# A change to a kernel

A Trainium2 kernel in raw Bass. Each change is traced through the code before it is run; then its result is given, and at the end why.

## The inputs

From the reference program:

~~~python
kernel_name = 'mk_adaln_d2_jaxref_r8_f4f94f'
~~~

The reference program's inputs, by name, type and shape:

~~~text
L0_attn_hidden_states: float32 [8, 512, 128]
L0_attn_Wq: float32 [128, 1024]
L0_attn_Wk: float32 [128, 256]
L0_attn_Wv: float32 [128, 256]
L0_attn_Wo: float32 [1024, 128]
L0_ffn_gate_w: float32 [8, 128]
L0_ffn_w1: float32 [8, 128, 512]
L0_ffn_w2: float32 [8, 512, 128]
L0_c: float32 [8, 128]
L0_wmod: float32 [128, 768]
L1_attn_w_q: float32 [128, 128]
L1_attn_w_k: float32 [128, 128]
L1_attn_w_v: float32 [128, 128]
L1_attn_w_o: float32 [128, 128]
L1_attn_rel_emb: float32 [65, 8]
L1_ffn_W1: float32 [8, 128, 512]
L1_ffn_b1: float32 [8, 512]
L1_ffn_W2: float32 [8, 512, 128]
L1_ffn_b2: float32 [8, 128]
L1_ffn_Wr: float32 [128, 8]
L1_ffn_br: float32 [8]
L1_c: float32 [8, 128]
L1_wmod: float32 [128, 768]
~~~

## The kernel

This version passes the check below. Parts that the changes do not touch are left out, as marked.

~~~python
from contextlib import ExitStack
import concourse.bass as bass
import numpy as np
# ... lines 4 to 9 stand in the diff
P = 128
B, S, D = 8, 512, 128
NT = S // P
# ... lines 13 to 19 left out
GRP = 4
E, F = 8, 512
FC = F // P
CAP = 2 * S // E
HALF = 4
# ... lines 25 to 28 left out
NU = H0 // GRP * NT
AUX, CTX = 6, 7
BACKS = 4
PARTS_K, PARTS_Q = (0, 0, 1, 1, 0, 2), (0, 1, 0, 1, 2, 0)
ROWS = HD1 * len(PARTS_K)
# ... lines 34 to 39 stand in the diff
        self.engine, self.seen = engine, {}
    def wait_ge(self, sem, value):
        if value > self.seen.get(sem.name, 0):
            self.engine.wait_ge(sem, value)
            self.seen[sem.name] = value
# ... lines 45 to 47 left out
    def mark(self, ins):
        self.n += 1
        ins.then_inc(self.sem, 1)
    def wait(self):
        self.waits.wait_ge(self.sem, self.n)
class Step:
    def __init__(self, kind, **of):
        self.kind = kind
        self.of = of
        self.aux = self.pool = self.n = None
# ... lines 58 to 60 left out
    def __init__(self, aux=0, pool=0):
        self.steps, self.aux, self.pool, self.count = [], aux, pool, {}
    def add(self, kind, aux=0, pool=0, **of):
        s = Step(kind, **of)
        s.aux, s.n = self.aux, self.count.get(kind, 0)
        self.aux += aux
        self.pool += pool
        s.pool = self.pool
        self.count[kind] = s.n + 1
        self.steps.append(s)
        return s
# ... lines 72 to 81 left out
def shape_constants():
# ... lines 83 to 85 left out
    out = {
# ... lines 87 to 90 left out
        "chunk_mask": (p[None, :] % CH == p[:, None] // HD1).astype(np.float32),
        "iota": np.tile(np.arange(P, dtype=np.float32), (P, 1)),
        "iota_col": p[:, None].astype(np.float32),
    }
# ... lines 95 to 100 stand in the diff
    return out
def band_index():
    i = np.arange(CH)[:, None]
    e = np.arange(BAND_W)[None, :] - BAND_E0
    return np.clip(e - i, -RMAX, 0) + RMAX
def build(nc, t, out):
    ctx = ExitStack()
    with ctx:
        def sb(name, shape, dt=F32):
            return ctx.enter_context(nc.sbuf_tensor(name, shape, dt))
        def semaphore(name):
            return ctx.enter_context(nc.semaphore(name))
        psum = ctx.enter_context(nc.psum_tensor("psum", [P, 8, BANK], F32))
        xT = sb("xT", [P, B * S])
        ffw = sb("ffw", [P, 2 * E * F])
        w1 = ffw[:, 0:E * F].rearrange("p (e f) -> p e f", e=E)
        w2 = ffw[:, E * F:2 * E * F].rearrange("p (e c d) -> p e c d", e=E, c=FC)
        arena = sb("arena", [P, ARENA])
        ident = sb("ident", [P, P])
        ident_bf = sb("ident_bf", [P, P], BF16)
        neg_ident = sb("neg_ident", [P, P], BF16)
        ones_bf = sb("ones_bf", [P, P], BF16)
# ... lines 123 to 125 left out
        mod = sb("mod", [P, 2, 6, B])
# ... lines 127 to 132 left out
        hT = sb("hT", [P, 2, S])
# ... lines 134 to 149 left out
        def carve(shape, restart=False):
            if restart:
                Arena.at = 0
            n = int(np.prod(shape))
            a = arena[:, Arena.at:Arena.at + n]
            Arena.at += n
            assert Arena.at <= ARENA, Arena.at
            names = "abcd"[:len(shape)]
            if len(shape) == 1:
                return a
            return a.rearrange(f"p ({' '.join(names)}) -> p {' '.join(names)}",
                               **{k: v for k, v in zip(names, shape)})
# ... lines 162 to 182 left out
        Arena.at = attention_at
# ... lines 184 to 196 left out
        Arena.at = tables_at
# ... lines 198 to 210 left out
        Arena.at = back_at
# ... lines 212 to 225 left out
        sc, gt, eq1, cum1, ex, rw0, rw1, top = (
            small[:, 2 * E + k * NT * E:2 * E + (k + 1) * NT * E].rearrange("p (n e) -> p n e", n=NT)
# ... lines 228 to 241 stand in the diff
            tok = xn1 if L else xn[:, b * NT:(b + 1) * NT, :]
            z = b % 2 if L else which == "f"
            return (tok, SC_A, SH_A, z) if which == "a" else (tok, SC_B, SH_B, z)
# ... lines 245 to 262 left out
        order = Order(pool=4)
        add = order.add
        st_of, centered, normed_h, tokened = {}, {}, {}, {}
        projected, rotated, value_of, out_of, routed, late_of = {}, {}, {}, {}, {}, {}
        cm_at, cm_counts = {}, {"v": 0, "a": 0}
# ... lines 268 to 274 stand in the diff
                L, what, b, i, z = (p[k] for k in ("L", "what", "b", "i", "z"))
# ... lines 276 to 297 left out
        def norm(L, which, b):
            normed_h[L, which, b] = add("norm", aux=1, L=L, which=which, b=b)
# ... lines 300 to 383 left out
        def spread_steps(side, steps, first, last):
            for k, f in enumerate(steps):
                side.setdefault(first + k * (last - first + 1) // len(steps), []).append(f)
# ... lines 387 to 393 left out
        side = {-1: first + [all_x, lambda: add("constant_parts", pool=3)]}
# ... lines 395 to 474 left out
        def qmask(a):
            qmask_of[a] = add("qmask", pool=GRP, a=a)
        def back1(b):
            back1_of[b] = add("back1", aux=1, b=b)
# ... lines 479 to 486 stand in the diff
                B * NU: [lambda: back1(B - 1), lambda: finish1(B - 1)]}
# ... lines 488 to 493 left out
        for a in range(2, B * NG):
            n = NT * (a - 2) + 2
            side.setdefault(n, []).append(lambda a=a: qmask(a))
# ... lines 497 to 532 stand in the diff
        v_constants = [s for s in order.steps if s.kind == "v_constants"][0]
# ... lines 534 to 547 stand in the diff
        aux_full, aux_drained, pool_done, dve_chain = (
            semaphore(n) for n in ("aux_full", "aux_drained", "pool_done", "dve_chain"))
        x_full, x_loaded, moments_ready, normed, rot_a, swapped, key_rest = (
            semaphore(n) for n in ("x_full", "x_loaded", "moments_ready", "normed", "rot_a", "swapped", "key_rest"))
        scored, colmax_dve, colmax_act, diag_ready, shifted, prob_ready, ctx_full, ctx_drained, recip, folded = (
            semaphore(n) for n in ("scored", "colmax_dve", "colmax_act", "diag_ready", "shifted", "prob_ready",
                                   "ctx_full", "ctx_drained", "recip", "folded"))
        colmax_ready = {"v": colmax_dve, "a": colmax_act}
        r_shift, r_exp, router_done, e_shift, e_exp, rw_ready = (
            semaphore(n) for n in ("r_shift", "r_exp", "router_done", "e_shift", "e_exp", "rw_ready"))
        split_cast, parts_cast, onehot_ready, gathered, xin_done, gate_full, gate_done = (
            semaphore(n) for n in ("split_cast", "parts_cast", "onehot_ready", "gathered", "xin_done", "gate_full",
                                   "gate_done"))
# ... lines 561 to 569 stand in the diff
            eng.wait_ge(meet, 5 * (s.n + 1))
        def stack_value(b):
            return 16 * 6 * (b // 2 + 1)
        def drained(s):
            return s.aux + 1
# ... lines 575 to 585 left out
        with nc.Block() as block:
            @block.sync
            def _(sp):
# ... lines 589 to 598 left out
                sp.dma_start(rope0, t["rope0"]).then_inc(d_w0, 16)
                sp.dma_start(wq, t["Wq"]).then_inc(d_w0, 16)
                sp.dma_start(wv, t["Wv"]).then_inc(d_w0, 16)
                sp.dma_start(causal_f, t["causal"]).then_inc(d_x, 16)
                sp.dma_start(xn[:, NT:B * NT, :], x_tok[:, NT:B * NT, :]).then_inc(d_x, 16)
                wo_src = t["Wo"].rearrange("(m half a c p) d -> m half p c a d", m=KV0 // 2, half=2, a=2, c=2)
                for m in range(KV0 // 2):
                    for half in range(2):
                        for c in range(2):
# ... lines 608 to 613 stand in the diff
                        if s.n == 0:
                            sp.dma_start(iota, t["iota"]).then_inc(d_iota, 16)
                            sp.dma_start(iota_col, t["iota_col"]).then_inc(d_iota, 16)
                            sp.dma_start(w1, t["L0_w1"].rearrange("e d f -> d e f")).then_inc(d_ff0, 16)
                            sp.dma_start(w2, t["L0_w2"].rearrange("e (c p) d -> p e c d", p=P)).then_inc(d_ff0, 16)
                            for dst, src in ((wq1, "w_qT"), (wk1, "w_kT"), (wv1, "w_vT"), (wo1, "w_oT"),
                                             (fold, "fold"), (rope1, "rope1"), (band, "band"),
                                             (chunk_mask, "chunk_mask")):
# ... lines 622 to 636 stand in the diff
                        w.wait_ge(pool_done, s.pool)
                        if what == "query":
                            sp.dma_start(q_dram[b], qf).then_inc(d_qf, 16)
                        sp.dma_start(parts_dram[b, which], part[:, which, :, :]).then_inc(d_parts[what], 16)
                        w.wait_ge(d_parts[what], 16 * (b + 1))
                        if b < 2:
                            w.wait_ge(y_done, 2 * E)
                        else:
                            w.wait_ge(scored, UNITS + (b - 1) * NU)
                        for r, pp in enumerate(parts_of):
                            row = 64 * (b % 2) + HD1 * r
                            sp.dma_start(stack[row:row + HD1, :, :],
                                         parts_dram[b, which, :, pp, :].rearrange("(h d) s -> d h s", h=H1)).then_inc(
                                             d_stack[b % 2][what], 16)
                    elif s.kind == "qload":
                        a = s["a"]
                        b, g = divmod(a, NG)
                        if a >= 2:
                            w.wait_ge(pool_done, qmask_of[a - 2].pool)
# ... lines 656 to 665 stand in the diff
            def _(pe):
                w = Waits(pe)
                def mm(o, lhsT, rhs, start, stop=True):
                    return pe.matmul(o, lhsT, rhs, start=start, stop=stop, skip_group_check=True)
                w.wait_ge(silu_ready, 1)
                w.wait_ge(d_const, CONST)
# ... lines 672 to 690 left out
                for s in order.steps:
# ... lines 692 to 948 left out
                    elif k == "finish1":
                        w.wait_ge(aux_drained, max(s.aux, drained(back1_of[s["b"]])))
                        mm(psum[:, AUX, :], wo1, ctx1T, True).then_inc(aux_full, 1)
                    elif k == "router1":
                        b = s["b"]
                        w.wait_ge(d_router, 48)
                        w.wait_ge(aux_drained, max(s.aux, drained(normed_h[1, "f", b])))
                        for n in range(NT):
# ... lines 957 to 1013 stand in the diff
                w.wait_ge(d_const, CONST)
                act.activation(mod_e[:, :, :], modc[:, :, :], ACT.Exp, scale=-1.0).then_inc(mod_exp, 1)
                for s in order.steps:
# ... lines 1017 to 1019 left out
                    elif k == "xload":
                        b = s["b"]
                        w.wait_ge(x_full, b + 1)
                        act.copy(xT[:, b * S:(b + 1) * S], psum[:, b % 4, :]).then_inc(x_loaded, 1)
# ... lines 1024 to 1029 stand in the diff
                        _, sc_row, sh_row, z = tokens_of(L, s["which"], b)
                        w.wait_ge(mod_ready, 1)
                        w.wait_ge(aux_full, s.aux + 1)
                        act.activation(hT[:, z, :], psum[:, AUX, :], ACT.Identity, scale=mod[:, L, sc_row, b:b + 1],
                                       bias=mod[:, L, sh_row, b:b + 1]).then_inc(aux_drained, 1)
# ... lines 1035 to 1107 left out
                    elif k == "gather":
                        b = s["b"]
                        for q in range(2):
                            w.wait_ge(gathered, 2 * b + q + 1)
                            act.activation(xin[:, 4 * q:4 * q + 4, b, :],
                                           psum[:, 2 * (b % 2) + q, :].rearrange("p (x c) -> p x c", x=4),
                                           ACT.Identity, scale=mod[:, 0, SC_B, b:b + 1],
                                           bias=mod[:, 0, SH_B, b:b + 1]).then_inc(xin_done, 1)
                    elif k == "up0":
                        r = s["r"]
# ... lines 1118 to 1144 stand in the diff
                chain = Chain(w, dve_chain)
                dve.memset(ones_bf[:, :], 1.0)
                w.wait_ge(d_const, CONST)
# ... lines 1148 to 1175 left out
                for s in order.steps:
# ... lines 1177 to 1352 left out
                    elif k == "slots":
                        r = s["r"]
                        w.wait_ge(d_iota, 32)
                        w.wait_ge(backed, r - 3)
                        w.wait_ge(slots_full, r + 1)
                        dve.tensor_scalar(back[:, r % BACKS, :], psum[:, r % 4, :], iota_col[:, 0:1], None,
                                          ALU.is_equal).then_inc(back_ready, 1)
                    elif k == "back" and s["x"] == E - 1:
                        b = s["b"]
                        cols = slice(b * S, (b + 1) * S)
# ... lines 1363 to 1368 stand in the diff
                        dve.tensor_tensor(v_head[:, s["b"] % 2, :, 0:HD1],
                                          psum[:, AUX, :].rearrange("p (a d) -> p a d", d=HD1),
                                          rel0_row.unsqueeze(1).to_broadcast([P, NT * H1, HD1]),
# ... lines 1372 to 1397 left out
                    elif k == "router1":
# ... lines 1399 to 1422 left out
                        dve.tensor_tensor(ex, sc, top[:, :, 0:1].to_broadcast([P, NT, E]), ALU.subtract).then_inc(
                            e_shift, 1)
                    elif k == "weights1":
# ... lines 1426 to 1428 left out
                        chain.mark(dve.tensor_tensor(ex, ex, gt, ALU.mult))
                        chain.wait()
# ... lines 1431 to 1461 stand in the diff
                chain = Chain(w, pool_done)
# ... lines 1463 to 1471 left out
                for s in order.steps:
# ... lines 1473 to 1566 left out
                    elif k == "before_gather":
# ... lines 1568 to 1575 left out
                        chain.mark(pool.tensor_tensor(parts[z][:, 2, :], tok, parts[z][:, 1, :], ALU.subtract))
# ... lines 1577 to 1583 stand in the diff
    a = {k: np.ascontiguousarray(v) for k, v in inputs.items()}
    arrays = {
        "x": a["L0_attn_hidden_states"], "Wq": a["L0_attn_Wq"], "Wk": a["L0_attn_Wk"], "Wv": a["L0_attn_Wv"],
        "Wo": a["L0_attn_Wo"], "gateT": a["L0_ffn_gate_w"].T, "L0_w1": a["L0_ffn_w1"], "L0_w2": a["L0_ffn_w2"],
        "L0_cT": a["L0_c"].T, "L0_wmod": a["L0_wmod"], "L1_cT": a["L1_c"].T, "L1_wmod": a["L1_wmod"],
# ... lines 1589 to 1596 stand in the diff
    nc = bacc.Bacc("TRN2", target_bir_lowering=False, num_devices=1)
# ... lines 1598 to 1606 left out
~~~

## The check

Each version is built for the chip and then run in the instruction-level simulator with its race detector on. The run must end, and the outputs must be finite and agree with the reference within bounds. A version can fail by a data race, a semaphore race, a deadlock, NaN or inf, wrong values, a read of memory that it has not written, or a refusal by the build. The simulator fills memory that was never written with NaN and refuses most reads of bytes that still belong to an earlier tile.

## Change 1, to the kernel above

~~~diff
--- before.py
+++ after.py
@@ -4,6 +4,7 @@
 from concourse import mybir
 F32 = mybir.dt.float32
 BF16 = mybir.dt.bfloat16
+U32 = mybir.dt.uint32
 ALU = mybir.AluOpType
 ACT = mybir.ActivationFunctionType
 AX = mybir.AxisListType
@@ -34,6 +35,13 @@
 SH_A, SC_A, GA_A, SH_B, SC_B, GA_B = range(6)
 QUAD = 32
 TABLES1 = QUAD + 2 * S + 4 * D + BAND_W + (NCH + 2) * P + P + 1 + HD1
+SLOTS = 256
+TILES = 2 * B * S // SLOTS + E - 1
+TILES_OF = B * S // SLOTS
+ROW = D + 4
+PACK = 2 * F + FC + D
+PACKS, SENT = 3, 4
+TABLE2 = NT * E + 2 * NT + TILES_OF + TILES
 ARENA = 27360
 class Waits:
     def __init__(self, engine):
@@ -95,6 +103,16 @@
     fold = np.zeros((P, QUAD), np.float32)
     fold[p, p % HD1] = 1.0
     out["fold"] = fold
+    out["before"] = (p[:, None] < p[None, :]).astype(np.float32)
+    n = np.arange(NT)
+    out["table2"] = np.concatenate([
+        np.tile(np.arange(E) * B * S + 1, (P, NT)),
+        (np.arange(2)[:, None] * B * S + n[None, :] * P).reshape(1, -1) + p[:, None],
+        np.tile(np.arange(TILES_OF) * SLOTS, (P, 1)),
+        np.tile(np.arange(TILES), (P, 1))], 1).astype(np.float32)
+    empty = np.zeros((SLOTS, ROW), np.uint32)
+    empty[:, D] = 2 * B * S + np.arange(SLOTS)
+    out["empty"] = empty.view(np.float32)
     keep = np.ones((P, NT * E), np.float32)
     keep[:, 0::E] = 0.0
     out["keep"] = keep
@@ -228,14 +246,50 @@
             for k in range(1, 9))
         rw = [rw0, rw1]
         ngt = small[:, 2 * E + 9 * NT * E:2 * E + 9 * NT * E + NT]
-        hid1 = carve([2, FC, S], restart=True)
-        acc = carve([2, NT, D])
-        b1 = carve([E, FC])
-        b2 = carve([D])
-        rwT = carve([2, S])
-        out_tok = carve([2, NT, D])
+        class Left:
+            at = 0
+        def leave(shape):
+            n = int(np.prod(shape))
+            a = ffw[:, Left.at:Left.at + n]
+            Left.at += n
+            assert Left.at <= 2 * E * F
+            names = "abcd"[:len(shape)]
+            if len(shape) == 1:
+                return a
+            return a.rearrange(f"p ({' '.join(names)}) -> p {' '.join(names)}",
+                               **{k: v for k, v in zip(names, shape)})
+        x_tokens = leave([B, NT, D])
+        gain = leave([B, D])
+        sent_row = leave([2, 2, NT, ROW])
+        table2 = leave([TABLE2])
+        first_row = table2[:, 0:NT * E].rearrange("p (n e) -> p n e", n=NT)
+        token_row = table2[:, NT * E:NT * E + 2 * NT].rearrange("p (k n) -> p k n", k=2)
+        full_tiles = table2[0:1, NT * E + 2 * NT:NT * E + 2 * NT + TILES_OF]
+        tile_no = table2[0:1, NT * E + 2 * NT + TILES_OF:]
+        earlier_f = leave([P])
+        earlier = leave([P // 2]).bitcast(BF16)
+        mask_bf = leave([NT * E // 2]).bitcast(BF16)
+        rank_base = leave([B + 1, E])
+        dest = leave([2, 2, NT]).bitcast(U32)
+        place, is_high, low_w = (leave([NT, E]) for _ in range(3))
+        high, low = leave([NT]), leave([NT])
+        pack = carve([PACKS, PACK], restart=True)
+        got = carve([SENT, SLOTS // P, ROW])
+        got_T = carve([2, SLOTS])
+        hid1 = carve([2, FC, SLOTS])
+        y_sum = carve([2, SLOTS // P, D])
+        y_out = carve([SENT, SLOTS // P, D])
+        both = carve([B, 2, NT, D])
+        more = carve([E, TILES_OF])[0:1]
+        tiles_of, tiles_to = carve([E])[0:1], carve([E])[0:1]
+        passed = carve([TILES, E])[0:1]
+        tile_expert, tile_first, tile_unit = (carve([TILES])[0:1] for _ in range(3))
+        expert_no, unit_no = carve([TILES]).bitcast(U32)[0:1], carve([TILES]).bitcast(U32)[0:1]
         parts_dram = nc.dram_tensor("qk_parts", (B, 2, P, 3, S), BF16, kind="Internal").ap()
         q_dram = nc.dram_tensor("q_rotated", (B, P, S), F32, kind="Internal").ap()
+        sent = nc.dram_tensor("sent", ((E + 1) * B * S, ROW), F32, kind="Internal").ap()
+        sent_tiles = sent.rearrange("(u r) c -> u r c", r=SLOTS)
+        y_dram = nc.dram_tensor("y_rows", (2 * B * S + SLOTS, D), F32, kind="Internal").ap()
         out_v = out.rearrange("b (n p) d -> p (b n) d", p=P)
         x_tok = t["x"].rearrange("b (n p) d -> p (b n) d", p=P)
         def tokens_of(L, which, b):
@@ -268,7 +322,7 @@
         units = []
         turned = {"n": 0, "pending": [], "last": [None, None]}
         sel_at, split_at, parts_at, h1_made, value1_of, expanded, finished = {}, {}, {}, {}, {}, {}, {}
-        gm_of, turn_of, back1_of, qmask_of = {}, {}, {}, {}
+        gm_of, turn_of, back1_of, qmask_of, hrow_of, rank_of, gains_of = {}, {}, {}, {}, {}, {}, {}
         def finish_rotations():
             while turned["pending"]:
                 p = turned["pending"].pop(0)
@@ -479,8 +533,15 @@
         def finish1(b):
             finished[b] = add("finish1", aux=1, b=b)
         def route2(b):
+            def hrow():
+                hrow_of[b] = add("hrow", aux=1, b=b)
+            def rank():
+                rank_of[b] = add("rank", aux=1, b=b)
             return [lambda: tokens(1, "f", b), lambda: stat(1, "f", b), lambda: center(1, "f", b),
-                    lambda: norm(1, "f", b), lambda: add("router1", aux=1, b=b), lambda: add("weights1", b=b)]
+                    lambda: norm(1, "f", b), lambda: add("router1", aux=1, b=b), lambda: add("weights1", b=b),
+                    hrow, rank, lambda: add("send", b=b)]
+        def gains(half):
+            gains_of[half] = add("gains", aux=1, half=half)
         NG = H1 // GRP
         side = {-1: [lambda: qload(0), lambda: qload(1), lambda: value1(0), lambda: qmask(0), lambda: qload(2),
                      lambda: qmask(1), lambda: qload(3)],
@@ -497,36 +558,15 @@
         for a in range(NG, B * NG):
             n = max(NT * (a - 4) + 2, (a // NG - 1) * NU + 8)
             side.setdefault(n, []).append(lambda a=a: qload(a))
-        spread_steps(side, route2(0), (B - 1) * NU + 4, (B - 1) * NU + 11)
+        for b in range(B - 1):
+            spread_steps(side, route2(b), (b + 1) * NU + 6, (b + 1) * NU + 14)
+        side.setdefault(9, []).append(lambda: gains(0))
+        side.setdefault(11, []).append(lambda: gains(1))
         order1 = [(g, i, k0) for g in range(H1 // GRP) for i, k0 in ((1, 4), (3, 0), (0, 4), (2, 0))]
         attention(1, order1, side, lambda: None)
         barrier()
-        def before2(b):
-            return route2(b) + [lambda: add("weightsT", aux=1, b=b), lambda: add("bias2", aux=1, b=b)]
-        def after2(b):
-            return [lambda: add("residual2", aux=1, b=b), lambda: add("store", b=b)]
-        side = {}
-        for b in range(B):
-            if b + 1 < B:
-                for k, f in enumerate(before2(b + 1)):
-                    side.setdefault(b * E + k, []).append(f)
-                for k, f in enumerate(after2(b)):
-                    side.setdefault((b + 1) * E + 1 + 2 * k, []).append(f)
-        for f in before2(0)[6:]:
+        for f in route2(B - 1):
             f()
-        add("up1", r=0)
-        for r in range(B * E):
-            if r + 1 < B * E:
-                add("up1", r=r + 1)
-            for f in side.get(r, []):
-                f()
-            add("down1", r=r)
-        for f in after2(B - 1):
-            f()
-        bias_of = {s["b"]: s for s in order.steps if s.kind == "bias2"}
-        weightsT_of = {s["b"]: s for s in order.steps if s.kind == "weightsT"}
-        residual_of = {s["b"]: s for s in order.steps if s.kind == "residual2"}
-        router1_of = {s["b"]: s for s in order.steps if s.kind == "router1"}
         by_n = {u["n"]: u for u in units}
         UNITS = B * NU
         constants_of = [s for s in order.steps if s.kind == "constant_parts"]
@@ -534,14 +574,23 @@
         late_n = {s["u"]["n"]: s.n for s in order.steps if s.kind == "late"}
         POOL_KINDS = ("constant_parts", "stat", "project", "rotated", "late", "split_prob", "before_gather",
                       "v_constants", "qmask")
-        d_const, d_x0, d_x, d_w0, d_wo, d_ff0, d_w1, d_ff1, d_iota, d_w2, d_router = (
-            semaphore(n) for n in ("d_const", "d_x0", "d_x", "d_w0", "d_wo", "d_ff0", "d_w1", "d_ff1", "d_iota",
-                                   "d_w2", "d_router"))
+        d_const, d_x0, d_x, d_w0, d_wo, d_ff0, d_w1, d_iota, d_router, d_fill, d_table2 = (
+            semaphore(n) for n in ("d_const", "d_x0", "d_x", "d_w0", "d_wo", "d_ff0", "d_w1", "d_iota",
+                                   "d_router", "d_fill", "d_table2"))
         d_parts = {w: semaphore(f"d_parts_{w}") for w in ("key", "query")}
         d_qf = semaphore("d_qf")
         d_qraw = [semaphore(f"d_qraw{z}") for z in range(2)]
         d_stack = [{w: semaphore(f"d_stack_{w}{z}") for w in ("key", "query")} for z in range(2)]
         d_out = [semaphore(f"d_out{b}") for b in range(B)]
+        d_sent = [semaphore(f"d_sent{z}") for z in range(2)]
+        d_pack = [semaphore(f"d_pack{z}") for z in range(PACKS)]
+        d_got = [semaphore(f"d_got{z}") for z in range(SENT)]
+        d_y = [semaphore(f"d_y{z}") for z in range(SENT)]
+        d_both = [semaphore(f"d_both{b}") for b in range(B)]
+        tables_ready, row_ready, tiles_ready = (semaphore(n) for n in ("tables_ready", "row_ready", "tiles_ready"))
+        turn2_full, got_ready, up2_full, hid2_done, down2_full, y2_drained, y2_ready, both_added, out_ready = (
+            semaphore(n) for n in ("turn2_full", "got_ready", "up2_full", "hid2_done", "down2_full", "y2_drained",
+                                   "y2_ready", "both_added", "out_ready"))
         meet = semaphore("meet")
         mod_exp, silu_ready, mod_full, mod_ready, consts_ready = (
             semaphore(n) for n in ("mod_exp", "silu_ready", "mod_full", "mod_ready", "consts_ready"))
@@ -561,9 +610,8 @@
         up_full, hid_done, down_full, y_done, slots_full, back_ready, backed, x1_ready = (
             semaphore(n) for n in ("up_full", "hid_done", "down_full", "y_done", "slots_full", "back_ready", "backed",
                                    "x1_ready"))
-        band_ready, band_full, band_done, out_full, out_copied, slots_chosen = (
-            semaphore(n) for n in ("band_ready", "band_full", "band_done", "out_full", "out_copied",
-                                   "slots_chosen"))
+        band_ready, band_full, band_done, slots_chosen = (
+            semaphore(n) for n in ("band_ready", "band_full", "band_done", "slots_chosen"))
         CONST, W0, XREST, WO, W1 = 16 * 5, 16 * 5, 16 * 2, 16 * 9, 16 * 9
         def meet_all(eng, s):
             eng.drain().then_inc(meet, 1)
@@ -608,6 +656,9 @@
                             sp.dma_start(wo[half * HD0:(half + 1) * HD0, 4 * m + 2 * c:4 * m + 2 * c + 2, :],
                                          wo_src[m, half, :, c]).then_inc(d_wo, 16)
                 sp.dma_start(gate, t["gateT"]).then_inc(d_wo, 16)
+                for e in range(E + 1):
+                    sp.dma_start(sent_tiles[e * TILES_OF:(e + 1) * TILES_OF],
+                                 t["empty"].unsqueeze(0).to_broadcast([TILES_OF, SLOTS, ROW])).then_inc(d_fill, 16)
                 for s in order.steps:
                     if s.kind == "barrier":
                         meet_all(sp, s)
@@ -622,15 +673,12 @@
                                 sp.dma_start(dst, t[src]).then_inc(d_w1, 16)
                             sp.dma_start(rel0_row, t["rel_emb"][0:1, :].partition_broadcast(P)).then_inc(d_w1, 16)
                         elif s.n == 1:
-                            sp.dma_start(w1, t["L1_W1"].rearrange("e d f -> d e f")).then_inc(d_ff1, 16)
-                            sp.dma_start(w2, t["L1_W2"].rearrange("e (c p) d -> p e c d", p=P)).then_inc(d_ff1, 16)
+                            sp.dma_start(table2, t["table2"]).then_inc(d_table2, 16)
+                            sp.dma_start(earlier_f, t["before"]).then_inc(d_table2, 16)
                             sp.dma_start(wr, t["Wr"]).then_inc(d_router, 16)
                             sp.dma_start(keep, t["keep"]).then_inc(d_router, 16)
                             sp.dma_start(br_row, t["br"].rearrange("(a e) -> a e", a=1).partition_broadcast(P)).then_inc(
                                 d_router, 16)
-                        else:
-                            sp.dma_start(b1, t["b1"]).then_inc(d_w2, 16)
-                            sp.dma_start(b2[0:E, :], t["b2"]).then_inc(d_w2, 16)
                     elif s.kind == "rotated" and s["L"]:
                         b, what = s["b"], s["what"]
                         which, parts_of, stack = ((0, PARTS_K, k_st) if what == "key" else (1, PARTS_Q, q_st))
@@ -656,10 +704,39 @@
                         w.wait_ge(d_qf, 16 * (b + 1))
                         for h in range(GRP):
                             sp.dma_start(qraw[:, a % 2, h, :], q_repeated(b, GRP * g + h)).then_inc(d_qraw[a % 2], 16)
-                    elif s.kind == "store":
-                        b = s["b"]
-                        w.wait_ge(out_copied, b + 1)
-                        sp.dma_start(out_v[:, b * NT:(b + 1) * NT, :], out_tok[:, b % 2, :, :]).then_inc(d_out[b], 16)
+                def load_pack(t2):
+                    e = sp.value_load(expert_no[:, t2:t2 + 1], min_val=0, max_val=E)
+                    w.wait_ge(y2_drained, t2 - PACKS + 1)
+                    sp.dma_start(pack[:, t2 % PACKS, :], t["pack"][bass.ds(e, 1), :, :].rearrange("a p c -> p (a c)")
+                                 ).then_inc(d_pack[t2 % PACKS], 16)
+                def load_rows(t2):
+                    u = sp.value_load(unit_no[:, t2:t2 + 1], min_val=0, max_val=(E + 1) * TILES_OF - 1)
+                    w.wait_ge(d_y[t2 % SENT], 16 * SLOTS // P * (t2 // SENT))
+                    sp.dma_start(got[:, t2 % SENT, :, :],
+                                 sent_tiles[bass.ds(u, 1), :, :].rearrange("a (s p) c -> p (a s) c", p=P)).then_inc(
+                                     d_got[t2 % SENT], 16)
+                w.wait_ge(tiles_ready, 1)
+                for t2 in range(PACKS):
+                    load_pack(t2)
+                for z in range(2):
+                    w.wait_ge(d_sent[z], 16 * 2 * NT * B // 2)
+                load_rows(0)
+                load_rows(1)
+                for t2 in range(TILES):
+                    if t2 + 2 < TILES:
+                        load_rows(t2 + 2)
+                    if t2 and t2 + PACKS - 1 < TILES:
+                        load_pack(t2 + PACKS - 1)
+                for z in range(SENT):
+                    w.wait_ge(d_y[z], 16 * SLOTS // P * len(range(z, TILES, SENT)))
+                for b in range(B):
+                    for k in range(2):
+                        rows = slice((k * B + b) * S, (k * B + b + 1) * S)
+                        sp.dma_start(both[:, b, k, :, :], y_dram[rows, :].rearrange("(n p) d -> p n d", p=P)).then_inc(
+                            d_both[b], 16)
+                for b in range(B):
+                    w.wait_ge(out_ready, b + 1)
+                    sp.dma_start(out_v[:, b * NT:(b + 1) * NT, :], both[:, b, 0, :, :]).then_inc(d_out[b], 16)
                 for b in range(B):
                     sp.wait_ge(d_out[b], 16)
             @block.tensor
@@ -957,57 +1034,64 @@
                             ins = mm(psum[:, AUX, n * E:(n + 1) * E], hT[:, b % 2, n * P:(n + 1) * P], wr,
                                      start=(n == 0))
                         ins.then_inc(aux_full, 1)
-                    elif k == "weightsT":
-                        b = s["b"]
-                        w.wait_ge(rw_ready, b + 1)
+                    elif k == "gains":
+                        w.wait_ge(mod_ready, 1)
                         w.wait_ge(aux_drained, s.aux)
+                        for q in range(4):
+                            b = 4 * s["half"] + q
+                            ins = mm(psum[:, AUX, q * P:(q + 1) * P],
+                                     mod[:, 1, GA_B, b:b + 1].to_broadcast([P, P]), ident[:, :], start=(q == 0))
+                        ins.then_inc(aux_full, 1)
+                    elif k == "hrow":
+                        b = s["b"]
+                        w.wait_ge(aux_drained, max(s.aux, drained(normed_h[1, "f", b])))
                         for n in range(NT):
-                            ins = pe.transpose(psum[0:E, AUX, n * P:(n + 1) * P], rw[b % 2][:, n, :], ident[:, :])
+                            ins = pe.transpose(psum[:, AUX, n * P:(n + 1) * P], hT[:, b % 2, n * P:(n + 1) * P],
+                                               ident[:, :])
                         ins.then_inc(aux_full, 1)
-                    elif k == "bias2":
-                        b = s["b"]
-                        w.wait_ge(d_w2, 32)
-                        w.wait_ge(aux_drained, max(s.aux, drained(weightsT_of[b])))
-                        for n in range(NT):
-                            ins = mm(psum[:, AUX, n * P:(n + 1) * P], rwT[0:E, b % 2, n * P:(n + 1) * P], b2[0:E, :],
-                                     start=(n == 0))
+                    elif k == "rank":
+                        w.wait_ge(tables_ready, 1)
+                        w.wait_ge(rw_ready, s["b"] + 1)
+                        w.wait_ge(aux_drained, s.aux)
+                        mm(psum[:, AUX, 0:NT * E], earlier, mask_bf, start=True)
+                        for n in range(1, NT + 1):
+                            ins = mm(psum[:, AUX, n * E:(NT + 1) * E], ones_bf[:, :], mask_bf[:, 0:(NT + 1 - n) * E],
+                                     False)
                         ins.then_inc(aux_full, 1)
-                    elif k == "up1":
-                        r = s["r"]
-                        b, x = divmod(r, E)
-                        w.wait_ge(d_ff1, 32)
-                        w.wait_ge(aux_drained, drained(normed_h[1, "f", b]))
-                        for c in range(FC):
-                            if r:
-                                w.wait_ge(hid_done, 2 * E * FC + FC * (r - 1) + c + 1)
-                            mm(psum[:, c, :], w1[:, x, c * P:(c + 1) * P], hT[:, b % 2, :], True).then_inc(up_full, 1)
-                    elif k == "down1":
-                        r = s["r"]
-                        b, x = divmod(r, E)
-                        z, ky = r % 2, 4 + r % 2
-                        if r >= 2:
-                            w.wait_ge(y_done, 2 * E + r - 1)
-                        for n in range(NT):
-                            for c in range(FC):
-                                w.wait_ge(hid_done, 2 * E * FC + FC * r + c + 1)
-                                ins = mm(psum[:, ky, n * P:(n + 1) * P], hid1[:, z, c, n * P:(n + 1) * P],
-                                         w2[:, x, c, :], start=(n == 0 and c == 0), stop=(c == FC - 1))
-                        ins.then_inc(down_full, 1)
-                    elif k == "residual2":
-                        b = s["b"]
-                        w.wait_ge(y_done, 2 * E + E * (b + 1))
-                        w.wait_ge(aux_drained, s.aux)
-                        for n in range(NT):
-                            ins = pe.transpose(psum[:, AUX, n * P:(n + 1) * P], acc[:, b % 2, n, :], ident[:, :])
-                        ins.then_inc(aux_full, 1)
-                    elif k == "store":
-                        b = s["b"]
-                        w.wait_ge(aux_drained, drained(residual_of[b]))
-                        w.wait_ge(out_copied, b)
-                        for n in range(NT):
-                            ins = pe.transpose(psum[:, 7, n * P:(n + 1) * P],
-                                               xT[:, b * S + n * P:b * S + (n + 1) * P], ident[:, :])
-                        ins.then_inc(out_full, 1)
+                def turn2(t2):
+                    w.wait_ge(d_got[t2 % SENT], 16 * (t2 // SENT + 1))
+                    w.wait_ge(got_ready, t2 - 1)
+                    for h in range(SLOTS // P):
+                        ins = pe.transpose(psum[:, 4 + t2 % 2, h * P:(h + 1) * P], got[:, t2 % SENT, h, 0:D],
+                                           ident[:, :])
+                    ins.then_inc(turn2_full, 1)
+                def up2(t2):
+                    w.wait_ge(d_pack[t2 % PACKS], 16 * (t2 // PACKS + 1))
+                    w.wait_ge(got_ready, t2 + 1)
+                    for h in range(FC // 2):
+                        w.wait_ge(hid2_done, FC * (t2 - 2) + 2 * h + 2)
+                        for c in (2 * h, 2 * h + 1):
+                            ins = mm(psum[:, 2 * (t2 % 2) + h, c % 2 * SLOTS:(c % 2 + 1) * SLOTS],
+                                     pack[:, t2 % PACKS, c * P:(c + 1) * P], got_T[:, t2 % 2, :], c % 2 == 0)
+                        ins.then_inc(up2_full, 1)
+                def down2(t2):
+                    w.wait_ge(y2_drained, t2 - 1)
+                    for c in range(FC):
+                        w.wait_ge(hid2_done, FC * t2 + c + 1)
+                        for h in range(SLOTS // P):
+                            ins = mm(psum[:, 6 + t2 % 2, h * P:(h + 1) * P], hid1[:, t2 % 2, c, h * P:(h + 1) * P],
+                                     pack[:, t2 % PACKS, F + c * D:F + (c + 1) * D], start=(c + h == 0),
+                                     stop=(c == FC - 1))
+                    ins.then_inc(down2_full, 1)
+                turn2(0)
+                turn2(1)
+                up2(0)
+                for t2 in range(TILES):
+                    if t2 + 2 < TILES:
+                        turn2(t2 + 2)
+                    if t2 + 1 < TILES:
+                        up2(t2 + 1)
+                    down2(t2)
             @block.scalar
             def _(act):
                 w = Waits(act)
@@ -1024,6 +1108,8 @@
                     elif k == "tokens":
                         tok, _, _, _ = tokens_of(s["L"], s["which"], s["b"])
                         w.wait_ge(aux_full, s.aux + 1)
+                        if s["L"] and s["which"] == "f":
+                            act.copy(x_tokens[:, s["b"], :, :], psum[:, AUX, :].rearrange("p (n d) -> p n d", n=NT))
                         act.copy(tok, psum[:, AUX, :].rearrange("p (n d) -> p n d", n=NT)).then_inc(aux_drained, 1)
                     elif k == "norm":
                         L, b = s["L"], s["b"]
@@ -1118,27 +1204,29 @@
                         for c in range(FC):
                             w.wait_ge(up_full, FC * r + c + 1)
                             act.activation(hid0[:, r % 2, c, :], psum[:, c, :], ACT.Gelu).then_inc(hid_done, 1)
-                    elif k == "up1":
-                        r = s["r"]
-                        w.wait_ge(d_w2, 32)
-                        for c in range(FC):
-                            w.wait_ge(up_full, 2 * E * FC + FC * r + c + 1)
-                            act.activation(hid1[:, r % 2, c, :], psum[:, c, :], ACT.Gelu_apprx_tanh,
-                                           bias=b1[:, r % E, c:c + 1]).then_inc(hid_done, 1)
                     elif k == "router1":
                         w.wait_ge(e_shift, s["b"] + 1)
                         act.activation(ex, ex, ACT.Exp).then_inc(e_exp, 1)
-                    elif k == "bias2":
+                    elif k == "gains":
                         w.wait_ge(aux_full, s.aux + 1)
-                        act.copy(acc[:, s["b"] % 2, :, :],
-                                 psum[:, AUX, :].rearrange("p (n d) -> p n d", n=NT)).then_inc(aux_drained, 1)
-                    elif k == "store":
-                        b = s["b"]
-                        if b >= 2:
-                            w.wait_ge(d_out[b - 2], 16)
-                        w.wait_ge(out_full, b + 1)
-                        act.copy(out_tok[:, b % 2, :, :],
-                                 psum[:, 7, :].rearrange("p (n d) -> p n d", n=NT)).then_inc(out_copied, 1)
+                        act.copy(gain[:, 4 * s["half"]:4 * s["half"] + 4, :],
+                                 psum[:, AUX, :].rearrange("p (b d) -> p b d", b=4)).then_inc(aux_drained, 1)
+                    elif k == "hrow":
+                        b = s["b"]
+                        w.wait_ge(d_sent[b % 2], 16 * 2 * NT * (b // 2))
+                        w.wait_ge(aux_full, s.aux + 1)
+                        for h in range(2):
+                            ins = act.copy(sent_row[:, b % 2, h, :, 0:D],
+                                           psum[:, AUX, :].rearrange("p (n d) -> p n d", n=NT))
+                        ins.then_inc(aux_drained, 1)
+                for t2 in range(TILES):
+                    w.wait_ge(down2_full, t2 - 1)
+                    for c in range(FC):
+                        w.wait_ge(up2_full, FC // 2 * t2 + c // 2 + 1)
+                        act.activation(hid1[:, t2 % 2, c, :],
+                                       psum[:, 2 * (t2 % 2) + c // 2, c % 2 * SLOTS:(c % 2 + 1) * SLOTS],
+                                       ACT.Gelu_apprx_tanh, bias=pack[:, t2 % PACKS, 2 * F + c:2 * F + c + 1]
+                                       ).then_inc(hid2_done, 1)
             @block.vector
             def _(dve):
                 w = Waits(dve)
@@ -1363,6 +1451,10 @@
                         w.wait_ge(backed, E * (b + 1))
                         dve.scalar_tensor_tensor(xT[:, cols], psum[:, 4 + b % 2, :], mod[:, 0, GA_B, b:b + 1], xT[:, cols],
                                                  ALU.mult, ALU.add).then_inc(x1_ready, 1)
+                    elif k == "v_constants":
+                        w.wait_ge(d_table2, 32)
+                        dve.tensor_copy(earlier, earlier_f)
+                        dve.memset(rank_base[:, 0, :], 0.0).then_inc(tables_ready, 1)
                     elif k == "value1":
                         w.wait_ge(pool_done, v_constants.pool)
                         w.wait_ge(aux_full, s.aux + 1)
@@ -1431,31 +1523,106 @@
                         chain.mark(dve.tensor_reduce(ngt, ex, AX.X, ALU.add))
                         chain.wait()
                         chain.mark(dve.reciprocal(ngt, ngt))
+                        if b:
+                            w.wait_ge(aux_full, rank_of[b - 1].aux + 1)
+                        dve.tensor_copy(mask_bf, gt.rearrange("p n e -> p (n e)"))
                         chain.wait()
                         dve.tensor_tensor(rw[b % 2], ex, ngt.unsqueeze(2).to_broadcast([P, NT, E]), ALU.mult).then_inc(
                             rw_ready, 1)
-                    elif k == "weightsT":
+                    elif k == "rank":
+                        b = s["b"]
+                        z = b % 2
+                        def over_e(a):
+                            return a.unsqueeze(2).to_broadcast([P, NT, E])
+                        w.wait_ge(d_sent[z], 16 * 2 * NT * (b // 2))
+                        w.wait_ge(tables_ready, 1)
+                        if b:
+                            w.wait_ge(aux_drained, drained(rank_of[b - 1]))
                         w.wait_ge(aux_full, s.aux + 1)
-                        dve.tensor_copy(rwT[0:E, s["b"] % 2, :], psum[0:E, AUX, :]).then_inc(aux_drained, 1)
-                    elif k == "down1":
-                        r = s["r"]
-                        b, x = divmod(r, E)
-                        if x == 0:
-                            w.wait_ge(aux_drained, drained(bias_of[b]))
-                        else:
-                            w.wait_ge(y_done, 2 * E + r)
-                        w.wait_ge(down_full, 2 * E + r + 1)
-                        for n in range(NT):
-                            ins = dve.scalar_tensor_tensor(acc[:, b % 2, n, :], psum[:, 4 + r % 2, n * P:(n + 1) * P],
-                                                           rw[b % 2][:, n, x:x + 1], acc[:, b % 2, n, :],
-                                                           ALU.mult, ALU.add)
-                        ins.then_inc(y_done, 1)
-                    elif k == "residual2":
-                        b = s["b"]
-                        cols = slice(b * S, (b + 1) * S)
-                        w.wait_ge(aux_full, s.aux + 1)
-                        dve.scalar_tensor_tensor(xT[:, cols], psum[:, AUX, :], mod[:, 1, GA_B, b:b + 1], xT[:, cols],
-                                                 ALU.mult, ALU.add).then_inc(aux_drained, 1)
+                        chain.wait()
+                        chain.mark(dve.tensor_tensor(place, psum[:, AUX, 0:NT * E].rearrange("p (n e) -> p n e", n=NT),
+                                                     rank_base[:, b, :].unsqueeze(1).to_broadcast([P, NT, E]), ALU.add))
+                        dve.tensor_tensor(rank_base[:, b + 1, :], psum[:, AUX, NT * E:(NT + 1) * E],
+                                          rank_base[:, b, :], ALU.add).then_inc(aux_drained, 1)
+                        chain.wait()
+                        chain.mark(dve.tensor_tensor(place, place, first_row, ALU.add))
+                        chain.wait()
+                        chain.mark(dve.tensor_tensor(place, place, gt, ALU.mult))
+                        chain.wait()
+                        chain.mark(dve.tensor_reduce(high, place, AX.X, ALU.max))
+                        chain.mark(dve.tensor_reduce(low, place, AX.X, ALU.add))
+                        chain.wait()
+                        chain.mark(dve.tensor_tensor(is_high, place, over_e(high), ALU.is_equal))
+                        chain.mark(dve.tensor_tensor(low, low, high, ALU.subtract))
+                        chain.wait()
+                        chain.mark(dve.tensor_tensor(is_high, is_high, rw[z], ALU.mult))
+                        chain.mark(dve.tensor_scalar(dest[:, z, 0, :], high, -1.0, None, ALU.add))
+                        chain.mark(dve.tensor_scalar(dest[:, z, 1, :], low, -1.0, None, ALU.add))
+                        chain.wait()
+                        chain.mark(dve.tensor_tensor(low_w, rw[z], is_high, ALU.subtract))
+                        chain.mark(dve.tensor_reduce(sent_row[:, z, 0, :, D + 1], is_high, AX.X, ALU.add))
+                        chain.wait()
+                        chain.mark(dve.tensor_reduce(sent_row[:, z, 1, :, D + 1], low_w, AX.X, ALU.add))
+                        dve.tensor_scalar(sent_row[:, z, :, :, :].bitcast(U32)[:, :, :, D], token_row, float(b * S), None,
+                                          ALU.add).then_inc(row_ready, 1)
+                        if b == B - 1:
+                            w.wait_ge(aux_drained, drained(s))
+                            chain.mark(dve.tensor_tensor(
+                                more, rank_base[0:1, B, :].unsqueeze(2).to_broadcast([1, E, TILES_OF]),
+                                full_tiles.unsqueeze(1).to_broadcast([1, E, TILES_OF]), ALU.is_gt))
+                            chain.wait()
+                            chain.mark(dve.tensor_reduce(tiles_of, more, AX.X, ALU.add))
+                            chain.mark(dve.memset(passed[:, 0, :], 1.0))
+                            chain.wait()
+                            chain.mark(dve.tensor_tensor_scan(tiles_to, passed[:, 0, :], tiles_of, 0.0, ALU.mult,
+                                                              ALU.add))
+                            chain.wait()
+                            chain.mark(dve.tensor_tensor(
+                                passed, tile_no.unsqueeze(2).to_broadcast([1, TILES, E]),
+                                tiles_to.unsqueeze(1).to_broadcast([1, TILES, E]), ALU.is_ge))
+                            chain.wait()
+                            chain.mark(dve.tensor_reduce(tile_expert, passed, AX.X, ALU.add))
+                            chain.wait()
+                            chain.mark(dve.tensor_tensor(passed, passed,
+                                                         tiles_of.unsqueeze(1).to_broadcast([1, TILES, E]), ALU.mult))
+                            chain.mark(dve.tensor_copy(expert_no, tile_expert))
+                            chain.wait()
+                            chain.mark(dve.tensor_reduce(tile_first, passed, AX.X, ALU.add))
+                            chain.wait()
+                            chain.mark(dve.scalar_tensor_tensor(tile_unit, tile_expert, float(TILES_OF), tile_no,
+                                                                ALU.mult, ALU.add))
+                            chain.wait()
+                            dve.tensor_tensor(unit_no, tile_unit, tile_first, ALU.subtract).then_inc(tiles_ready, 1)
+                def rows_T(t2):
+                    w.wait_ge(turn2_full, t2 + 1)
+                    w.wait_ge(up2_full, FC // 2 * (t2 - 1))
+                    dve.tensor_copy(got_T[:, t2 % 2, :], psum[:, 4 + t2 % 2, 0:SLOTS]).then_inc(got_ready, 1)
+                rows_T(0)
+                rows_T(1)
+                for t2 in range(TILES):
+                    z = t2 % SENT
+                    if t2 + 2 < TILES:
+                        rows_T(t2 + 2)
+                    w.wait_ge(down2_full, t2 + 1)
+                    w.wait_ge(y2_ready, t2 - 1)
+                    dve.tensor_tensor(y_sum[:, t2 % 2, :, :],
+                                      psum[:, 6 + t2 % 2, 0:SLOTS].rearrange("p (s d) -> p s d", d=D),
+                                      pack[:, t2 % PACKS, 2 * F + FC:PACK].unsqueeze(1).to_broadcast(
+                                          [P, SLOTS // P, D]), ALU.add).then_inc(y2_drained, 1)
+                    w.wait_ge(y2_drained, t2 + 1)
+                    w.wait_ge(d_y[z], 16 * SLOTS // P * (t2 // SENT))
+                    for h in range(SLOTS // P):
+                        ins = dve.tensor_scalar(y_out[:, z, h, :], y_sum[:, t2 % 2, h, :], got[:, z, h, D + 1:D + 2],
+                                                None, ALU.mult)
+                    ins.then_inc(y2_ready, 1)
+                for b in range(B):
+                    w.wait_ge(aux_drained, drained(gains_of[b // 4]))
+                    w.wait_ge(both_added, b + 1)
+                    chain.mark(dve.tensor_tensor(both[:, b, 0, :, :], both[:, b, 0, :, :],
+                                                 gain[:, b, :].unsqueeze(1).to_broadcast([P, NT, D]), ALU.mult))
+                    chain.wait()
+                    dve.tensor_tensor(both[:, b, 0, :, :], both[:, b, 0, :, :], x_tokens[:, b, :, :],
+                                      ALU.add).then_inc(out_ready, 1)
             @block.gpsimd
             def _(pool):
                 w = Waits(pool)
@@ -1577,7 +1744,28 @@
                     elif k == "v_constants":
                         chain.wait()
                         chain.mark(pool.memset(v_head[:, :, :, :].rearrange("p a b c -> p (a b c)"), 1.0))
+                    elif k == "send":
+                        b = s["b"]
+                        w.wait_ge(d_fill, 16 * (E + 1))
+                        w.wait_ge(aux_drained, drained(hrow_of[b]))
+                        w.wait_ge(row_ready, b + 1)
+                        for h in range(2):
+                            for n in range(NT):
+                                pool.indirect_dma_start(
+                                    sent, bass.IndirectOffsetOnAxis(ap=dest[:, b % 2, h, n:n + 1], axis=0),
+                                    sent_row[:, b % 2, h, n, :], None).then_inc(d_sent[b % 2], 16)
                     assert chain.n == s.pool or k not in POOL_KINDS, (k, chain.n, s.pool)
+                for t2 in range(TILES):
+                    z = t2 % SENT
+                    w.wait_ge(y2_ready, t2 + 1)
+                    for h in range(SLOTS // P):
+                        pool.indirect_dma_start(
+                            y_dram, bass.IndirectOffsetOnAxis(ap=got[:, z, h, D:D + 1].bitcast(U32), axis=0),
+                            y_out[:, z, h, :], None).then_inc(d_y[z], 16)
+                for b in range(B):
+                    w.wait_ge(d_both[b], 32)
+                    pool.tensor_tensor(both[:, b, 0, :, :], both[:, b, 0, :, :], both[:, b, 1, :, :],
+                                       ALU.add).then_inc(both_added, 1)
 def kernel(**inputs):
     import concourse.bacc as bacc
     from concourse.bass_utils import run_bass_kernel_spmd
@@ -1589,8 +1777,10 @@
         "w_qT": a["L1_attn_w_q"].T, "w_kT": a["L1_attn_w_k"].T, "w_vT": a["L1_attn_w_v"].T,
         "w_oT": a["L1_attn_w_o"].T, "rel_emb": a["L1_attn_rel_emb"],
         "band": a["L1_attn_rel_emb"][band_index()].transpose(0, 2, 1).reshape(P, BAND_W),
-        "L1_W1": a["L1_ffn_W1"], "b1": a["L1_ffn_b1"].reshape(E, FC, P).transpose(2, 0, 1),
-        "L1_W2": a["L1_ffn_W2"], "b2": a["L1_ffn_b2"],
+        "pack": np.concatenate([
+            a["L1_ffn_W1"], a["L1_ffn_W2"].reshape(E, FC, P, D).transpose(0, 2, 1, 3).reshape(E, P, F),
+            a["L1_ffn_b1"].reshape(E, FC, P).transpose(0, 2, 1),
+            np.broadcast_to(a["L1_ffn_b2"][:, None, :], (E, P, D))], 2)[[*range(E), E - 1]],
         "Wr": a["L1_ffn_Wr"], "br": a["L1_ffn_br"],
     }
     arrays.update(shape_constants())
~~~

### Trace

1. Hunks in order.
- Constants: `SLOTS = 256`, `TILES = 39`, `TILES_OF = 16`, `ROW = 132`, `PACK = 1156`, `PACKS, SENT = 3, 4`, `TABLE2 = 95`.
- Host tables: `before`, `table2`, `empty`.
- Buffers: `leave` carves `ffw`, the arena is recarved, and DRAM `sent` and `y_dram` are added.
- Order: `hrow`, `rank`, `send` and `gains` are added; the dense `up1`/`down1` loop goes.
- Semaphores: a new set, with `d_ff1`, `d_w2`, `out_full`, `out_copied` removed.
- SP: fills `sent`, loads `table2`/`earlier_f` at barrier 1, then runs the tile loads and stores.
- PE: `gains`, `hrow`, `rank` in AUX; tile banks 0-3, 4-5, 6-7.
- ACT: `x_tokens`, `gain`, `sent_row`, tile Gelu.
- DVE: ranks, tile tables, tile sums.
- Pool: scatters and the final add.
- Host: `pack` replaces the weights.

2. Space. `ffw` has 8192 columns. `leave` takes 4096 + 1024 + 2112 + 95 + 128 + 64 + 16 + 72 + 16 + 96 + 8 = 7727, so its assert holds. The arena sum is 3468 + 1056 + 512 + 2048 + 512 + 1024 + 8192, plus under 700, which is far below 27360.

3. Does any `ffw` write meet layer-0 weights? The `table2` load follows `meet_all` at `s.n == 1`, where the old code reloaded this same tensor. The other new writers serve layer-1 steps. One exception to note: DVE waits `d_table2, 32` at `v_constants`. If that step preceded barrier 1, DVE would never arrive there. The line that adds it is left out; its printed consumers `value1` and `rank` are layer-1 steps.

4. Unwritten bytes: `sent_row` columns D+2 and D+3 have no writer, yet the scatter sends all 132 columns. The region lies at `ffw` columns 5120-7231, formerly inside `w2`, which was loaded in full. Those bytes are stale but written, and nothing uses those two columns of `got`.

5. Rank matmuls. The first, `start=True`, writes columns 0-31 and clears the bank's bits. With n=1, columns 8-39 receive mask blocks 0-3; columns 32-39 have clear bits and are overwritten, the rest accumulate. The Trainium skill's PSUM page gives exactly this rule for a matmul without the first flag. After n=4, block j holds the sum of blocks 0 to j-1, and block 4 the full count. `earlier[p, i] = p < i` counts earlier tokens, as needed.

6. Rank on DVE. `place` gains `e*4096 + 1` and is masked, so unchosen entries are 0. `high` is the maximum and `low` the sum minus it; subtracting 1 gives rows below 32768, exact in fp32. Each dependent operation has `chain.wait()` between. `rank_base[b]` is guarded by the wait on `drained(rank_of[b - 1])`. `mask_bf` is rewritten only after `aux_full` of the previous rank, so PE has finished reading it.

7. Buffers of `send`. Each batch issues 8 scatters, 128 counts on `d_sent[b % 2]`. For b=2 the wait is 128, for b=7 it is 384, and the final wait is 512: each names every earlier increment on its semaphore. `send` waits for all nine fills, the ACT drain and `row_ready`. Its destination rows are unique.

8. Tile tables. `tiles_to` is a running sum from the scan with multiplier 1. `tile_expert` lies in 0..8, and `pack` has nine entries. At most 32 + 7 = 39 tiles are needed. A surplus tile reads unit 128 + (tile − total), at most 134 of 144. `expert_no` is finished before the last `chain.wait()`, so `tiles_ready` covers it.

9. Tile trips. Banks: up2 uses 0-1 or 2-3, turn2 4 or 5, down2 6 or 7.
- t2=0: PE issues turn2(0), turn2(1), up2(0), turn2(2), up2(1), down2(0). turn2(2) waits `got_ready` 1; up2(1) waits 2. DVE supplies both before its loop.
- t2=10: turn2(12) needs `got_ready` 11. DVE's rows_T(12) needs `up2_full` 22, which is up2(10), issued earlier. up2(11) h=0 needs `hid2_done` 38, the first two reads of tile 9. down2(10) needs `y2_drained` 9, tile 8, the last user of bank 6.
- SP's load_rows(12) needs `d_y[0]` 32*3 = 96, through tile 8; load_pack(12) needs `y2_drained` 10, tile 9, the last user of pack slot 0.
- t2=38: no turn2 or up2 remains; down2(38) waits `y2_drained` 37.

No cycle appears. ACT's wait on `down2_full, t2 - 1` protects the `hid1` slot.

10. Bank 6 is also AUX. Rank(7) reads AUX before `tiles_ready`, SP loads rows only after that, and PE waits `d_got`. That chain closes the collision. Within up2, the second chunk shares its bank with the first, but the start flag only comes first, so its columns are overwritten. down2's h=1 columns behave likewise.

11. `hT` reuse. `hrow` reads `hT[:, b % 2]` on PE. Any later norm waits for its own AUX transposes, queued behind those reads, and the Trainium skill's TensorE page says matmuls complete in program order. Could a norm "a" of equal parity fall between norm "f" and `hrow`? Layer-1 preparation for later batches shares these units, and its placement is left out, so this stays unresolved rather than a finding.

12. Scatter to `y_dram`. Real rows are unique. Padding rows go to 8192 + slot: distinct inside a tile, but repeated across tiles. Two surplus tiles, say 37 and 38, both write all 256 rows on different `d_y` semaphores, and Pool waits for neither before the other. The Trainium skill's DMA page says such DMAs are not ordered, so this is an unordered write pair. The rows carry weight 0, and the final loads take only rows 0-8191, so no value depends on it. Only a detector that resolves indirect addresses, or treats the whole tensor as written, would report it.

13. The end. SP waits for every `d_y`: z=0 to 2 hold ten tiles, 320, and z=3 nine, 288. `both` gets two loads per batch, Pool waits 32, DVE scales by `gain` and adds `x_tokens`. The `gains` matmul with a broadcast `lhsT` and the identity yields mod[n] on every row. `out_ready` releases each store.

14. Host packing. W1 is [E, 128, 512]; W2 becomes [E, 128, 512]; then 4 and 128 columns: 1156. Slices `F + c*D`, `2*F + c` and `2*F + FC` match.

15. Weighing. No printed line gives a wrong value, a hang or an illegal operand. The riskiest new access is the repeated padding row of `y_dram`: a possible race report, harmless to the output because the final loads stop at row 8191. Next are the hidden positions of `v_constants` and the layer-1 norms. For the reuse of `got`, `w.wait_ge(d_y[t2 % SENT], ...)` closes it. The forecast is a pass, with the padding writes as the chief doubt.

Verdict before the run: it passes the check (chance of passing: 60 in 100).

### Result

The version failed with a data race.

~~~text
RaceCondition: Single-core race (core 0)
WRITE(y_rows) without proper synchronization with prior op WRITE(y_rows) that updates d_y0 to 304, but this WRITE only waited on d_y0 >= 288. Both are SDMA packets (numbered per (queue, engine) ring, over the whole run, in the order their producers registered them): prior is packet #136 on SWDGE queue 0 (qPoolDynamic) engine 3; current is packet #138 on SWDGE queue 0 (qPoolDynamic) engine 3: same ring (engine 3), but no packet from #136 up to (not including) #138 carries DMB or WB, and a bit on the later packet itself orders nothing before it. Remedy: DMB or WB on the earlier packet (or one be [cut]
Prior Instruction I-24226 :  PL DMACopy out=[dt.float32@y_rows_set:[[128, 8448], [1, 128]]] in=[dt.float32@arena_set+7596:[[27360, 128], [1, 128]], dt.uint32@arena_set+3596:[[27360, 128], [1, 1]], R[Pool_last_index_24224]] queue=qPoolDynamic mode=Copy oob_is_err=True cce_op=AluOpType.bypass single_packet=False ant_dge_precooked=False  update:S[d_y0]+=16
Current Instruction I-24233 :  PL DMACopy out=[dt.float32@y_rows_set:[[128, 8448], [1, 128]]] in=[dt.float32@arena_set+7852:[[27360, 128], [1, 128]], dt.uint32@arena_set+3860:[[27360, 128], [1, 1]], R[Pool_last_index_24231]] queue=qPoolDynamic mode=Copy oob_is_err=True cce_op=AluOpType.bypass single_packet=False ant_dge_precooked=False  update:S[d_y1]+=16
~~~

## Trying a fix

Step 12 found it: `d_y0` reaches 304 (9 × 32 + 16) at tile 36's first scatter; the current write, on `d_y1`, is tile 37's first. Both carry padding rows of `y_rows`, ordered only to 288, tile 32. Pool must wait for each previous tile's scatters.

~~~diff
--- before.py
+++ after.py
@@ -1759,4 +1759,5 @@
                     z = t2 % SENT
                     w.wait_ge(y2_ready, t2 + 1)
+                    w.wait_ge(d_y[(t2 - 1) % SENT], 16 * SLOTS // P * ((t2 - 1) // SENT + 1))
                     for h in range(SLOTS // P):
                         pool.indirect_dma_start(
~~~

Before tile 37 Pool now waits for `d_y[0]` at 320, all increments through tile 36; the chain covers every earlier tile. At tile 0 the count is 0 and is skipped. A tile's own 256 rows are distinct, and its two scatters need no order. Only DMAs already issued satisfy the wait, so no cycle arises, and no space is added. The main risk is a fault in the final `both` loads, additions or values that this report hid. Chance of passing: 80 in 100.

The patched version passed the check.

The run confirms that ordering each tile's scatters after the previous tile's clears the report; the patched version was not run on a chip. The patch cures the fault but adds more order than needed: tiles of real rows only now wait too. "Pool must wait for each previous tile's scatters" is therefore too strong: padding rows that differ from unit to unit of `sent`, in place of the one `empty` broadcast to all of them, with a larger `y_dram`, would by the code also remove the overlap; that was not run.

## Why change 1 failed

By the Trainium skill's DMA page, a later write is not ordered after an earlier one, even on one engine and queue; the completion semaphore gives that order. Before the change no printed line scattered rows: `acc` was summed on DVE under `y_done`, and each batch was stored once, to its own slice of `out_v`. The padded rows have weight 0 and the final `rows` slices stop before row 8192, so only the checker objects.

The trace in hindsight. Step 12 found the hazard and step 15 discounted it. Step 12 says "Pool waits for neither before the other", cites the page that leaves such DMAs unordered, and then leans on "no value depends on it". The check lists a data race as a failure in its own right, so a dead row is no excuse.

Step 12 also left open whether the detector resolves indirect addresses. The report falls late, not at the first two scatters, so it likely does; but both readings that step 12 names would have reported a race.

The printed code sufficed. The wait `d_y[z], 16 * SLOTS // P * (t2 // SENT)` reaches only tile t2 − 4, and `np.arange(SLOTS)` repeats in every tile. Step 12's example, tiles 37 and 38, was a neighbour of the reported pair. The recounted totals in steps 2, 7, 8, 9 and 13 hold. Step 11 was left unresolved; the patched version leaves those lines alone and passed.

To carry over. When several indirect scatters write one tensor, check whether any index, padding included, repeats across two of them with no completion wait between: an unordered write to a row nobody reads still fails a race check.
